# A change to a kernel

A Trainium2 kernel in raw Bass. Each change is traced through the code before it is run; then its result is given, and at the end why.

## The inputs

From the reference program:

~~~python
kernel_name = 'mk_decoder_preln_d2_seqx_r8_7d42bb'
~~~

The reference program's inputs, by name, type and shape:

~~~text
x: float32 [2, 512, 128]
ctx_1024: float32 [2, 77, 128]
L0_attn_Wq: float32 [128, 128]
L0_attn_bq: float32 [128]
L0_attn_Wk: float32 [128, 128]
L0_attn_bk: float32 [128]
L0_attn_Wv: float32 [128, 128]
L0_attn_bv: float32 [128]
L0_attn_Wo: float32 [128, 128]
L0_attn_bo: float32 [128]
L0_attn_sample_idx: int32 [256]
L0_xattn_Wq: float32 [128, 128]
L0_xattn_bq: float32 [128]
L0_xattn_Wk: float32 [128, 128]
L0_xattn_bk: float32 [128]
L0_xattn_Wv: float32 [128, 128]
L0_xattn_bv: float32 [128]
L0_xattn_Wo: float32 [128, 128]
L0_xattn_bo: float32 [128]
L0_ffn_router_weight: float32 [16, 128]
L0_ffn_e_bias: float32 [16]
L0_ffn_gate_w: float32 [16, 64, 128]
L0_ffn_up_w: float32 [16, 64, 128]
L0_ffn_down_w: float32 [16, 128, 64]
L0_ffn_sh_gate_w: float32 [128, 128]
L0_ffn_sh_up_w: float32 [128, 128]
L0_ffn_sh_down_w: float32 [128, 128]
L1_attn_w_r: float32 [128, 128]
L1_attn_w_k: float32 [128, 128]
L1_attn_w_v: float32 [128, 128]
L1_attn_w_g: float32 [128, 128]
L1_attn_w_o: float32 [128, 128]
L1_attn_time_maa_k: float32 [128]
L1_attn_time_maa_v: float32 [128]
L1_attn_time_maa_r: float32 [128]
L1_attn_time_maa_g: float32 [128]
L1_attn_time_decay: float32 [16]
L1_attn_time_faaaa: float32 [16]
L1_attn_ln_g: float32 [128]
L1_attn_ln_b: float32 [128]
L1_xattn_W_q: float32 [128, 128]
L1_xattn_b_q: float32 [128]
L1_xattn_W_k: float32 [128, 128]
L1_xattn_b_k: float32 [128]
L1_xattn_W_v: float32 [128, 128]
L1_xattn_b_v: float32 [128]
L1_xattn_W_o: float32 [128, 128]
L1_xattn_b_o: float32 [128]
L1_ffn_router_w: float32 [4, 128]
L1_ffn_rn_g: float32 [128]
L1_ffn_rn_b: float32 [128]
L1_ffn_w1: float32 [4, 128, 256]
L1_ffn_ln_g: float32 [4, 256]
L1_ffn_ln_b: float32 [4, 256]
L1_ffn_w2: float32 [4, 256, 128]
L1_ffn_on_g: float32 [128]
L1_ffn_on_b: float32 [128]
~~~

## The kernel

This version passes the check below. Parts that the changes do not touch are left out, as marked.

~~~python
from contextlib import ExitStack
import concourse.bass as bass
from concourse import mybir
ALU = mybir.AluOpType
ACT = mybir.ActivationFunctionType
AXX = mybir.AxisListType.X
F32 = mybir.dt.float32
BF16 = mybir.dt.bfloat16
F32R = mybir.dt.float32r
I32 = mybir.dt.int32
U32 = mybir.dt.uint32
P = 128
D = 128
B, S = 2, 512
T = B * S
NT = T // P
CB = S // P
H, HD = 16, 8
# ... lines 19 to 21 left out
G = H // 4
NC = 77
NCP = NC + 1
HK = H * NC
NB = -(-HK // P)
VW = D + H
# ... lines 28 to 41 left out
WA = ["a_q", "a_k", "a_v", "a_o"]
WB = ["x0_q", "x0_k", "x0_v", "x0_o", "x1_q", "x1_k", "x1_v", "x1_o"]
WR = ["w_r", "w_k", "w_v", "w_g", "w_o"]
def build(nc, x, sidx, consts, small, selx, bdx, cols, rows, wa, wb, ctxt, wm, rw, wr, tdrow, urow, w1, w2, rwf, ebias, out):
    with ExitStack() as ctx:
        def sb(name, shape, dt=F32):
            return ctx.enter_context(nc.sbuf_tensor(name, shape, dt))
        made = {}
        def s(name):
            if name not in made:
                made[name] = ctx.enter_context(nc.semaphore(name))
            return made[name]
        ps = ctx.enter_context(nc.psum_tensor("ps", [P, 8, 512], F32))
        cst = sb("cst", [P, 6 * P + 512])
        ident, ones, inv_s = cst[:, 0:P], cst[:, P:2 * P], cst[:, 2 * P:3 * P]
# ... lines 57 to 78 left out
        ur = sb("ur", [P, H])
# ... lines 80 to 85 left out
        def w(n):
            for names, t in ((WA, wa_sb), (WB, wb_sb), (WR, wr_sb)):
                if n in names:
                    i = names.index(n)
                    return t[:, i * P:(i + 1) * P]
# ... lines 91 to 98 left out
        QT = big[:, 7168:8192].rearrange("p (b n) -> p b n", b=B)
# ... lines 100 to 108 left out
        Qh_f, Qh = sb2("Qh", [P, B, S])
        Ql_f, Ql = sb2("Ql", [P, B, S])
        Qp_f, Qp = sb2("Qp", [P, G, T])
        bd_f, bd = sb2("bd", [P, 4096])
        sel4 = sb("sel4", [P, 4, G * P], F32R)
        QH, QL, KH, KL = range(4)
        terms = {QH: slice(0, 2), QL: slice(2, 4), KH: slice(0, 4, 2), KL: slice(1, 4, 2)}
        Kxh2 = sb("Kxh2", [P, B * NS], F32R)
        Kxl2 = sb("Kxl2", [P, B * NS], F32R)
        Kbd = sb("Kbd", [P, 2, B, KP])
        Vst = sb("Vst", [P, 2, B, 3, P])
        headsum = sb("headsum", [P, 3, 32])
        indT = sb("indT", [P, KP], F32R)
        mxp = sb("mxp", [P, B, CB, P])
        mneg = sb("mneg", [P, B, S], F32R)
        bkm = sb("bkm", [P, 2, 4])
        gm = sb("gm", [P, 4])
        ctx4 = big[:, 0:B * KP].rearrange("p (b n) -> p b n", b=B)
        Wtab = sb("Wtab", [P, H, P])
        rpow = sb("rpow", [P, P])
        kpow = sb("kpow", [P, P])
        lamr = sb("lamr", [P, P])
        lamc = sb("lamc", [P, 4])
        def xchunk(c, src):
            return src[:, c // CB, (c % CB) * P:(c % CB + 1) * P]
        def xnchunk(c):
            return xnT[:, c // CB, 1 + (c % CB) * P:1 + (c % CB + 1) * P]
        block = ctx.enter_context(nc.Block())
# ... lines 137 to 144 stand in the diff
        OH = bd[:, :].rearrange("p (c n) -> p c n", c=NT)
        OHT = big[:, 4096:8192].rearrange("p (c n) -> p c n", c=NT)
        ohs = aux[:, 0:1024].rearrange("p (c n) -> p c n", c=CB)
        xsamp = aux[:, 1024:1536].rearrange("p (b n) -> p b n", b=B)
        KsT = aux[:, 1536:2048].rearrange("p (b n) -> p b n", b=B)
        Qbd = aux[:, 1024:2048].rearrange("p (b h n) -> p b h n", b=B, h=H)
        Pa = aux[:, 2048:3072].rearrange("p (i n) -> p i n", i=2)
        PTa = aux[:, 3072:4096].rearrange("p (i n) -> p i n", i=2)
        sidx_i = aux[:, 3072:3072 + NS].bitcast(I32)
        sidx_f = aux[:, 3072 + NS:3072 + 2 * NS]
        kbar = sb("kbar", [P, B])
        kbarbd = sb("kbarbd", [P, B, H])
        Mx = sb("Mx", [P, CB, B, H])
        MT = attnT[0:32, :, :]
        v8 = sb("v8", [32, SLOTS])
        idx = sb("idx", [32, SLOTS], U32)
        idxf = sb("idxf", [32, SLOTS])
        idxT = sb("idxT", [32, 32])
        idxcol = sb("idxcol", [P, 8])
        diag = [Kxh2[0:32, :], Kxl2[0:32, :]]
        ones_r = sb("ones_r", [32, P], F32R)
        Vmb = sb("Vmb", [P, B, D])
        Vmc = sb("Vmc", [P, B])
        nmx = sb("nmx", [P, 8])
        nb = sb("nb", [P, 8])
        rsum = sb("rsum", [P, 8])
        rinv = sb("rinv", [P, 8])
        dgt = attnT[:, 1, 0:256].rearrange("p (n d) -> p n d", n=8)
# ... lines 173 to 182 left out
        rt = aux[:, 2048:2560].rearrange("p (c n) -> p c n", c=NT)
        masked = sb("masked", [P, NT, E + 4])
        struck = sb("struck", [P, NT, E + 4])
        top8 = sb("top8", [P, NT, 8])
        rank = sb("rank", [P, NT, E])
        den = sb("den", [P, NT])
        comb = bd_f[:, 2560:3584].rearrange("p (c q n) -> p c q n", c=NT, q=4)
        combT = aux[:, 3072:4096].rearrange("p (b n) -> p b n", b=B)
        pairsel = sb("pairsel", [P, 2 * P])
        hs = [Qp_f[:, i // 2, (i % 2) * S:(i % 2 + 1) * S] for i in range(8)] + [bd_f[:, 0:S]] + \
             [big[:, 4096 + i * S:4096 + (i + 1) * S] for i in range(8)] + [bd_f[:, 2048:2048 + S]]
        GU_BANK = ((0, 2), (1, 3), (6, 7))
        W_BANK = (1, 3, 0, 2)
        wmix = sb("wmix", [P, 4, 2, P])
        mixc = sb("mixc", [P, 4])
        spare = sb("spare", [P, 1])
        Rbd = bd_f[:, :].rearrange("p (b j t) -> p b j t", b=B, j=4)
        KTr = Ql_f
        Pr = big[:, 4096:8192].rearrange("p (i h t) -> p i h t", i=2, h=H)
        Rw = aux[:, 0:1024].rearrange("p (b n) -> p b n", b=B)
        Ktm = aux[:, 1024:2048].rearrange("p (c n) -> p c n", c=NT)
        GT = aux[:, 2048:3072].rearrange("p (b n) -> p b n", b=B)
        Vx = big[:, 0:4096].rearrange("p (i h n) -> p i h n", i=2, h=H)
        gv = sb("gv", [P, B, CB * H])
        gn = sb("gn", [P, B, CB * H])
        gy = sb("gy", [P, B, CB * H])
        gx = [attnT[:, 0, :], KT[:, 0, :]]
        yc = aux[:, 3072:4096].rearrange("p (b n) -> p b n", b=B)
# ... lines 211 to 216 stand in the diff
               Qp_f[:, :, :].rearrange("p g t -> p (g t)")[:, 0:2 * FE * FH])]
        hn = [hn[0][:, c, :] for c in range(CB)] + [hn[1 + c // 2][:, c % 2, :] for c in range(CB)]
        hidT = [big[:, 4096:8192].rearrange("p (k n) -> p k n", k=8), aux[:, :].rearrange("p (k n) -> p k n", k=8)]
        otm = bd_f[:, 2048:3072].rearrange("p (c n) -> p c n", c=NT)
        rank_parts = [bd_f[:, o:o + 128].rearrange("p (c a b) -> p c a b", c=NT, a=FE) for o in (3072, 3200)]
        HB = (0, 2, 6)
        def F_DONE(n):
            return FE * n
        fsm = sb("fsm", [P, NT, FE])
        fw = sb("fw", [P, NT, FE])
        f1 = sb("f1", [P, NT])
        f2 = sb("f2", [P, NT])
        lg = sb("lg", [P, NT, FE])
        rwgb = sb("rwgb", [P, 2 * FE])
        fst = sb("fst", [P, FE, 6])
        fmv = sb("fmv", [P, NT, FE, 2])
        fve = sb("fve", [P, NT, FE])
        frs = sb("frs", [P, NT, FE])
        fnm = sb("fnm", [P, NT, FE])
        @block.sync
        def _(sp):
            sp.dma_start(x_tm[:, 0:CB, :], x_v[:, 0:CB, :]).then_inc(s("x_in0"), 16)
            sp.dma_start(cst[:, 0:P], consts[:, 0:P]).then_inc(s("in_id"), 16)
            sp.dma_start(x_tm[:, CB:NT, :], x_v[:, CB:NT, :]).then_inc(s("x_in1"), 16)
            sp.dma_start(sm[:, :], small).then_inc(s("in_first"), 16)
            sp.dma_start(sidx_i, sidx).then_inc(s("in_first"), 16)
            sp.dma_start(wa_sb[:, :], wa).then_inc(s("in_attn"), 16)
            sp.dma_start(colsb[:, :], cols).then_inc(s("in_attn"), 16)
# ... lines 245 to 273 left out
        def _(pe):
            mm, tr = nc.tensor.matmul, nc.tensor.transpose
            def keep_warm(n, bank, cols=512):
                for _ in range(n):
                    mm(ps[:, bank, 0:cols], const16[:, 0:P], const16[:, 0:cols], start=True, stop=True)
            def turn_batch(k, b, bank):
                for j in range(CB):
                    pe.wait_ge(s("xn"), NT * k + CB * b + j + 1)
                    i = tr(ps[:, bank, j * P:(j + 1) * P], xn_tm[:, CB * b + j, :], ident)
                i.then_inc(s("xnT_ps"), 1)
            def ln_transpose(k, sem="xn", out_sem="xnT_ps", bank=6):
                for b in range(B):
                    for j in range(CB):
                        pe.wait_ge(s(sem), NT * k + CB * b + j + 1)
                        i = tr(ps[:, bank + b, j * P:(j + 1) * P], xn_tm[:, CB * b + j, :], ident)
                    i.then_inc(s(out_sem), 1)
            pe.wait_ge(s("filled"), 1)
# ... lines 291 to 295 left out
            def a_queries(b):
                pe.wait_ge(s("xnT"), b + 1)
                mm(ps[:, 4 + b, :], w("a_q"), xnT[:, b, 1:S + 1], start=True, stop=True).then_inc(s("a_q_ps"), 1)
# ... lines 299 to 303 left out
                pe.wait_ge(s("xsamp"), b + 1)
                mm(ps[:, 2 + b, 0:NS], w("a_k"), xsamp[:, b, :], start=True, stop=True).then_inc(s("ks_ps"), 1)
            a_queries(0)
            pe.wait_ge(s("ohs"), 1)
            a_sample(0)
            turn_batch(0, 1, 5)
            keep_warm(2, 3)
            a_sample_keys(0)
            a_sample(1)
            keep_warm(3, 3)
            def pre_groups():
                for i, (l, kind) in enumerate(PRE_ORDER):
                    if i:
                        pe.wait_ge(s("pre"), i)
                    if kind == "k":
                        r = mm(ps[:, 6, 0:B * NCP], w(f"x{l}_k"), ctxT[:, :, :].rearrange("p b n -> p (b n)"),
                               start=True, stop=True)
                    else:
                        pe.wait_ge(s("ctxrep"), 1)
                        for c in range(3):
                            r = mm(ps[0:CW, 6, c * P:(c + 1) * P], ctx4[:, kind, c * CW:(c + 1) * CW], w(f"x{l}_v"),
                                   start=True, stop=True)
                    r.then_inc(s("pre_ps"), 1)
                    yield
            pre = pre_groups()
            def a_pack(m):
                b, g = m // G, m % G
                pe.wait_ge(s("a_ql"), b + 1)
# ... lines 332 to 340 stand in the diff
                if m:
                    pe.wait_ge(s("a_bd"), 2 * m)
                for g in (2 * gg, 2 * gg + 1):
                    o = ps[:, 7, (g % 2) * NS:(g % 2 + 1) * NS]
                    mm(o, sel4[:, KH, g * P:(g + 1) * P], Ksh[:, b, :], start=True, stop=False)
                    i = mm(o, sel4[:, KL, g * P:(g + 1) * P], Ksl[:, b, :], start=False, stop=True)
                i.then_inc(s("a_kp_ps"), 1)
            def a_key_columns(b):
                pe.wait_ge(s("a_bd"), 4) if b == 0 else pe.wait_ge(s("a_k"), 1)
                mm(ps[:, 7, :], w("a_k"), xnT[:, b, 1:S + 1], start=True, stop=True).then_inc(s("a_k_ps"), 1)
            def a_value_rows(b):
                pe.wait_ge(s("a_bd"), 6) if b == 0 else pe.wait_ge(s("a_v"), 1)
                for j in range(CB):
                    i = mm(ps[:, 7, j * P:(j + 1) * P], xnchunk(CB * b + j), w("a_v"), start=True, stop=True)
                i.then_inc(s("a_v_ps"), 1)
            pe.wait_ge(s("sel"), 1)
            a_keys(0)
            a_pack(0)
            a_queries(1)
            a_sample_keys(1)
            groups = 0
            for n in range(B * G * CB):
                m, j = n // CB, n % CB
                b, g = m // G, m % G
                pair = 2 * (n % 3)
                if j == 0:
                    pe.wait_ge(s("a_bd"), m + 1)
                    pe.wait_ge(s("a_qp"), m + 1)
                if n == 0:
                    pe.wait_ge(s("xsamp"), 2)
                if n == 1:
                    pe.wait_ge(s("ks"), 2)
                if n == 2:
                    pe.wait_ge(s("a_q"), 2)
                if n >= 3:
                    pe.wait_ge(s("mx"), n - 2)
                for v in range(2):
                    i = mm(ps[:, pair + v, :], Qp[:, g, b * S + j * P:b * S + (j + 1) * P],
                           bda[:, m % 4, 2 * v:2 * v + 2, :], start=True, stop=True)
                i.then_inc(s("as_ps"), 1)
                if n % 4 == 0 and m + 1 < B * G:
                    if groups:
                        pe.wait_ge(s("pre"), groups)
                    a_pack(m + 1)
                elif n in KEYS_AT:
                    if n == KEYS_AT[1]:
                        pe.wait_ge(s("a_k"), 2)
                    if n == KEYS_AT[2]:
                        pe.wait_ge(s("a_v"), 2)
                    a_keys(1 + KEYS_AT.index(n))
                elif n in COLUMNS_AT:
                    a_key_columns(COLUMNS_AT.index(n))
                elif n in ROWS_AT:
                    a_value_rows(ROWS_AT.index(n))
                elif n in PRE_AT:
                    if groups == 0:
                        pe.wait_ge(s("in_ctx"), 16 * 9)
# ... lines 398 to 426 stand in the diff
                for c in range(CB):
                    mm(ps[:, 2, 256 + b:257 + b], V_tm[:, CB * b + c, :], inv_s[:, 0:1], start=(c == 0), stop=False)
                mm(ps[:, 2, 256 + b:257 + b], row("a_bv")[0:1, :], ones[0:1, 0:1], start=False, stop=True).then_inc(s("vm_ps"), 1)
            keep_warm(18, 5)
            pe.wait_ge(s("ones_r"), 1)
            for b in range(B):
                pe.wait_ge(s("diag"), b + 1)
                mm(ps[:, b, :], ones_r[:, :], diag[b], start=True, stop=True).then_inc(s("ib_ps"), 1)
# ... lines 435 to 440 stand in the diff
                    i = mm(ps[:, 2 + b, :], Ql[:, b, c * P:(c + 1) * P], OH[:, CB * b + c, :], start=False, stop=(c == CB - 1))
                i.then_inc(s("qs_ps"), 1)
            def a_output(b):
                pe.wait_ge(s("a_at"), b + 1)
                for c in range(CB * b, CB * b + CB):
                    i = mm(ps[:, 6 + b, (c % CB) * P:(c % CB + 1) * P], xchunk(c, attnT), w("a_o"), start=True, stop=True)
                i.then_inc(s("a_op_ps"), 1)
            NG = B * G
            for n in range(NG + 3):
                if n < NG:
                    b, g = n // G, n % G
                    if n == 0:
                        selected_queries(0)
                    pe.wait_ge(s("qbd"), b + 1)
                    pe.wait_ge(s("a_exp"), n - 1) if n >= 2 else pe.wait_ge(s("oh"), n + 1)
                    mm(ps[:, n % 2, :], Qbd[:, b, 4 * g:4 * g + 4, :].rearrange("p h n -> p (h n)"), KT[:, b, :],
                       start=True, stop=True).then_inc(s("ag_ps"), 1)
                if n == 0:
                    selected_queries(1)
                m = n - 1
                if 0 <= m < NG:
                    b, g = m // G, m % G
                    pe.wait_ge(s("a_exp"), m + 1)
                    pe.wait_ge(s("pta"), m - 1) if m >= 2 else pe.wait_ge(s("qbd"), m + 1)
                    for c in range(CB):
                        i = tr(ps[:, 2 + m % 2, c * P:(c + 1) * P], Pa[:, m % 2, c * P:(c + 1) * P], ident)
                    i.then_inc(s("pta_ps"), 1)
# ... lines 468 to 488 left out
            def context(l, k, pairs):
# ... lines 490 to 495 left out
                pe.wait_ge(s("pre"), 3 * l + 1)
                def natural(b, r):
# ... lines 498 to 501 left out
                    elif b == 0:
                        pe.wait_ge(s("x_mx"), done + r - len(pairs) + 1)
                    elif r == 0:
                        pe.wait_ge(s("x_qt"), 2 * l + 2)
                        pe.wait_ge(s("x_mx"), done - 2)
                    elif r == 1:
# ... lines 508 to 514 left out
                def max_transpose(b, j):
                    pe.wait_ge(s("x_mx"), 16 * l + (2 * j + 2 if b == 0 else 16))
                    i = tr(ps[:, MAX_BANK[b], j * P:(j + 1) * P], mxp[:, b, j, :], ident)
# ... lines 518 to 626 left out
            def r_project_rows(b):
# ... lines 628 to 631 left out
                for j in range(CB):
                    i = tr(ps[:, (6, 4)[b], j * P:(j + 1) * P], KTr[:, b, j * P:(j + 1) * P], ident)
# ... lines 634 to 645 left out
            def gate_up(n):
# ... lines 647 to 651 left out
                elif n in (2, 3, 4):
# ... lines 653 to 667 left out
            def down(b, i):
# ... lines 669 to 673 left out
                for c in range(CB):
                    r = mm(ps[:, 6 + b, c * P:(c + 1) * P], hs[n][:, c * P:(c + 1) * P],
                           wm_sb[:, (2 * NM + i) * P:(2 * NM + i + 1) * P], start=(i == NM - 1 and c == 0),
                           stop=(i == NM - 2), skip_group_check=True)
# ... lines 678 to 691 left out
            for c in range(NT):
                i = mm(ps[:, 4, c * E:(c + 1) * E], xnchunk(c), rw_sb[:, 0:E], start=True, stop=True)
# ... lines 694 to 698 left out
            for b in range(B):
                for c in range(CB):
                    i = tr(ps[:, 5 - b, c * P:(c + 1) * P], comb[:, CB * b + c, :, :].rearrange("p q n -> p (q n)"), ident)
# ... lines 702 to 747 left out
            def r_out(c):
                b, j = c // CB, c % CB
                y = ps[:, 6 + b, j * P:(j + 1) * P]
                if j:
                    pe.wait_ge(s("state"), b * (CB - 1) + j)
                    mm(y, St[:, (b * (CB - 1) + j - 1) % 2, :], xchunk(c, Rw), start=False, stop=False, skip_group_check=True)
# ... lines 754 to 757 left out
                for k in range(4):
                    for g in range(G):
                        h, strip = 4 * g + k, slice(32 * g, 32 * g + 32)
                        i = mm(ps[strip, 6 + b, j * P:(j + 1) * P], Vx[:, c % 2, h, strip], Pr[:, c % 2, h, :],
                               start=(j == 0 and k == 0), stop=(k == 3), skip_group_check=True)
# ... lines 763 to 767 left out
            def r_variance(b):
                pe.wait_ge(s("r_sq"), b + 1)
                for j in range(CB):
                    i = mm(ps[:, 6 + b, j * H:(j + 1) * H], sq[:, b, j * P:(j + 1) * P], hmask, start=True, stop=True)
                i.then_inc(s("r_var_ps"), 1)
            def r_spread(b):
                pe.wait_ge(s("r_rs"), b + 1)
                for j in range(CB):
                    i = mm(ps[:, 6 + b, j * P:(j + 1) * P], gx[b][:, j * P:(j + 1) * P],
                           ident, start=True, stop=True)
                i.then_inc(s("r_sp_ps"), 1)
            def r_output(b):
# ... lines 780 to 782 left out
                for c in range(CB * b, CB * b + CB):
                    i = mm(ps[:, 4 + b, (c % CB) * P:(c % CB + 1) * P], xchunk(c, yc), w("w_o"), start=True, stop=True)
# ... lines 785 to 843 left out
            def f_hidden(c):
# ... lines 845 to 847 left out
                for v in range(2):
                    i = mm(ps[:, HB[c % 3] + v, :], xnchunk(c), w1_sb[:, v * 512:(v + 1) * 512], start=True, stop=True)
                i.then_inc(s("f_h_ps"), 1)
            def f_turn(b, qs):
                pe.wait_ge(s("f_hn"), F_DONE(CB * (b + 1)))
                for q in qs:
# ... lines 854 to 858 left out
                    for j in range(CB):
                        i = tr(ps[:, 4 + r % 2, j * P:(j + 1) * P], hn[CB * b + j][:, q * P:(q + 1) * P], ident)
# ... lines 861 to 894 left out
            for c in range(NT):
                mm(ps[:, 4, c * FE:(c + 1) * FE], xnchunk(c), rwgb[:, 0:FE], start=True, stop=True)
# ... lines 897 to 925 left out
        def _(act):
            A = nc.scalar.activation
            def copy_batch(k, b, bank):
                act.wait_ge(s("xnT_ps"), 2 * k + b + 1)
                A(xnT[:, b, 1:S + 1], ps[:, bank, :], ACT.Copy).then_inc(s("xnT"), 1)
            def ln_copy(k):
                for b in range(B):
                    if k == 0 and b == 0:
                        act.wait_ge(s("filled"), 2)
                    act.wait_ge(s("xnT_ps"), 2 * k + b + 1)
                    A(xnT[:, b, 1:S + 1], ps[:, 6 + b, :], ACT.Copy).then_inc(s("xnT"), 1)
            def sample_copy(b):
                act.wait_ge(s("xsamp_ps"), b + 1)
                A(xsamp[:, b, :], ps[:, b, 0:NS], ACT.Copy).then_inc(s("xsamp"), 1)
# ... lines 940 to 942 left out
            def sample_keys_high(b):
                act.wait_ge(s("ks"), b + 1)
                A(Ksh[:, b, :], KsT[:, b, :], ACT.Copy).then_inc(s("ksh"), 1)
            def query_copy_first(b):
                act.wait_ge(s("a_q_ps"), b + 1)
                A(QT[:, b, :], ps[:, 4 + b, :], ACT.Identity, bias=col("a_bq")).then_inc(s("a_q"), 1)
            def query_high(b):
                act.wait_ge(s("a_q"), b + 1)
                A(Qh[:, b, :], QT[:, b, :], ACT.Copy).then_inc(s("a_qh"), 1)
            act.wait_ge(s("filled"), 2)
# ... lines 953 to 962 left out
            def key_blocks(m, vs=(0, 1)):
                act.wait_ge(s("a_kp_ps"), m + 1)
                for v in vs:
                    u = 2 * m + v
                    if u >= 4:
                        act.wait_ge(s("as_ps"), CB * (u - 3))
                    for j in range(4):
                        i = A(bda[:, u % 4, j, :], ps[:, 7, v * NS:(v + 1) * NS], ACT.Copy, scale=quad[:, j:j + 1])
                    i.then_inc(s("a_bd"), 1)
            def query_rows(m):
                act.wait_ge(s("a_pk_ps"), m + 1)
                A(Qp[:, m % G, (m // G) * S:(m // G + 1) * S], ps[:, 6, :], ACT.Copy).then_inc(s("a_qp"), 1)
            def key_columns(b):
                act.wait_ge(s("a_k_ps"), b + 1)
                A(KT[:, b, :], ps[:, 7, :], ACT.Identity, bias=col("a_bk")).then_inc(s("a_k"), 1)
            def value_rows(b):
                act.wait_ge(s("a_v_ps"), b + 1)
                A(V_tm[:, CB * b:CB * b + CB, :], ps[:, 7, :].rearrange("p (c d) -> p c d", c=CB), ACT.Copy).then_inc(s("a_v"), 1)
            key_blocks(0, (0,))
            query_rows(0)
            sample_keys(1)
            query_copy_first(1)
            key_blocks(0, (1,))
            sample_keys_high(1)
            query_high(1)
            def pre_copies():
                for i, (l, kind) in enumerate(PRE_ORDER):
                    act.wait_ge(s("pre_ps"), i + 1)
                    if kind == "k":
                        act.wait_ge(s("bkm"), 2)
                        src = ps[:, 6, 0:B * NCP].rearrange("p (b n) -> p b n", b=B)[:, :, 0:NC]
                        for j in range(4):
                            r = A(Kbd[:, l, :, j * NC:(j + 1) * NC], src, ACT.Identity, scale=gm[:, j:j + 1], bias=bkm[:, l, j:j + 1])
                    else:
                        r = A(Vst[0:CW, l, kind, :, :], ps[0:CW, 6, 0:3 * P].rearrange("p (c n) -> p c n", c=3), ACT.Copy)
                    r.then_inc(s("pre"), 1)
                    yield
            pre = pre_copies()
            for n in range(B * G * CB):
# ... lines 1002 to 1008 stand in the diff
                elif n in ROWS_AT:
# ... lines 1010 to 1019 stand in the diff
                    A(lamc[:, 0:1], col("td"), ACT.Exp).then_inc(s("lam"), 1)
                if n == 13:
                    act.wait_ge(s("lam_ok"), 4)
# ... lines 1023 to 1033 stand in the diff
            for i, (wn, mn) in enumerate((("w_r", "maa_r"), ("w_k", "maa_k"), ("w_v", "maa_v"), ("w_g", "maa_g"))):
                o = COL[mn] - COL["maa_k"]
                A(wmix[:, i, 0, :], w(wn), ACT.Copy, scale=mixc[:, o:o + 1]).then_inc(s("wmix"), 1)
                A(wmix[:, i, 1, :], w(wn), ACT.Copy, scale=col(mn)).then_inc(s("wmix"), 1)
            act.wait_ge(s("vm_ps"), B)
            A(Vmb[:, :, :].rearrange("p b d -> p (b d)"), ps[:, 2, 0:2 * P], ACT.Copy).then_inc(s("vm"), 1)
            A(Vmc[:, :], ps[:, 2, 256:256 + B], ACT.Copy).then_inc(s("vm"), 1)
            def attended(b):
                act.wait_ge(s("ao_ps"), b + 1)
                A(attnT[:, b, :], ps[:, 6 + b, :], ACT.Identity, bias=Vmc[:, b:b + 1]).then_inc(s("a_at"), 1)
            for n in range(B * G + 1):
                if n < B * G:
                    act.wait_ge(s("nb"), n + 1)
                    if n >= 2:
                        act.wait_ge(s("pta_ps"), n - 1)
                    A(Pa[:, n % 2, :], ps[:, n % 2, :], ACT.Exp, bias=nb[:, n:n + 1], scale=ASCALE,
                      accum_out=rsum[:, n:n + 1]).then_inc(s("a_exp"), 1)
                m = n - 1
                if m >= 0:
                    act.wait_ge(s("pta_ps"), m + 1)
                    if m >= 2:
                        act.wait_ge(s("pva_ps"), m - 1)
                    A(PTa[:, m % 2, :], ps[:, 2 + m % 2, :], ACT.Copy).then_inc(s("pta"), 1)
                if n == B * G - 2:
                    attended(0)
            attended(1)
            def query_copy(l, b, bank):
                act.wait_ge(s("x_q_ps"), 2 * l + b + 1)
                A(QTx[:, b, :], ps[:, bank, :], ACT.Identity, bias=col(f"x{l}_bq")).then_inc(s("x_qt"), 1)
            def context(l):
                def negative_max(b):
                    act.wait_ge(s("x_mt_ps"), 2 * l + b + 1)
                    A(mneg[:, b, :], ps[:, MAX_BANK[b], :], ACT.Copy, scale=-1.0).then_inc(s("x_mneg"), 1)
                if l == 0:
                    act.wait_ge(s("in_sel"), 16)
                    for q in range(4):
                        i = A(pairsel[32 * q:32 * q + E, :].rearrange("p (v n) -> p v n", v=2),
                              sel_sb[0:E, :].rearrange("p (v q n) -> p v q n", v=2, q=4)[:, :, q, :], ACT.Copy)
# ... lines 1072 to 1099 left out
            for b in range(B):
                act.wait_ge(s("cT_ps"), b + 1)
                A(combT[:, b, :], ps[:, 5 - b, :], ACT.Copy).then_inc(s("combT"), 1)
# ... lines 1103 to 1105 left out
            def r_blocks(b, h):
                ts = slice(h * 256, (h + 1) * 256)
                act.wait_ge(s("r_pj_ps"), 4 * b + 1)
                for j in range(4):
                    i = A(Rbd[:, b, j, ts], ps[:, 4, ts], ACT.Copy, scale=gm[:, j:j + 1])
                i.then_inc(s("rbd"), 1)
            def r_keys(b):
                act.wait_ge(s("r_pj_ps"), 4 * b + 2)
                A(KTr[:, b, :], ps[:, (5, 7)[b], :], ACT.Copy).then_inc(s("r_kt"), 1)
            def r_values(b):
                act.wait_ge(s("r_pj_ps"), 4 * b + 4)
                A(V_tm[:, CB * b:CB * b + CB, :], ps[:, 7, :].rearrange("p (c d) -> p c d", c=CB),
                  ACT.Copy).then_inc(s("r_vt"), 1)
# ... lines 1119 to 1121 left out
            def r_sum(b):
                act.wait_ge(s("y_ps"), 4 * CB * (b + 1))
                A(yc[:, b, :], ps[:, 6 + b, :], ACT.Copy).then_inc(s("r_y"), 1)
# ... lines 1125 to 1128 left out
            A(rwgb[:, 0:FE], rw_sb[:, E:E + FE], ACT.Copy, scale=col("rn_g")).then_inc(s("rwgb"), 1)
            A(rwgb[:, FE:2 * FE], rw_sb[:, E:E + FE], ACT.Copy, scale=col("rn_b")).then_inc(s("rwgb"), 1)
# ... lines 1131 to 1182 left out
        def _(dve):
# ... lines 1184 to 1200 left out
            def ln_norm(k, b):
                dve.wait_ge(s("rstd"), 2 * k + b + 1)
                for c in range(CB * b, CB * b + CB):
                    V.tensor_scalar(xn_tm[:, c, :], x_tm[:, c, :], mv[:, c, 0:1], rstd[:, c:c + 1],
                                    ALU.subtract, ALU.mult).then_inc(s("xn"), 1)
            def add_residual(bank, b, sem, ops):
                dve.wait_ge(s(ops), b + 1)
                cs = slice(CB * b, CB * b + CB)
                V.tensor_tensor(x_tm[:, cs, :], ps[:, bank, :].rearrange("p (c d) -> p c d", c=CB), x_tm[:, cs, :],
                                ALU.add).then_inc(s(sem), CB)
# ... lines 1211 to 1221 left out
            V.tensor_copy(indT[:, 0:4 * NC].rearrange("p (j n) -> p j n", j=4),
                          gm[:, :].unsqueeze(2).broadcast_to([P, 4, NC])).then_inc(s("gm"), 1)
            dve.wait_ge(s("in_attn"), 16 * 2)
            for l in range(2):
                V.tensor_scalar(bkm[:, l, :], gm[:, :], col(f"x{l}_bk"), None, ALU.mult).then_inc(s("bkm"), 1)
            def query_low(b):
                dve.wait_ge(s("a_qh"), b + 1)
                V.tensor_tensor(Ql[:, b, :], QT[:, b, :], Qh[:, b, :].bitcast(F32), ALU.subtract).then_inc(s("a_ql"), 1)
            def sample_keys_low(b):
                dve.wait_ge(s("ksh"), b + 1)
                V.tensor_tensor(Ksl[:, b, :], KsT[:, b, :], Ksh[:, b, :].bitcast(F32), ALU.subtract).then_inc(s("ksl"), 1)
            def sample_mean(b):
                link(V.reduce_sum(kbar[:, b:b + 1], KsT[:, b, :], AXX))
                V.tensor_scalar(kbarbd[:, b, :], hmask, kbar[:, b:b + 1], 1.0 / NS, ALU.mult, ALU.mult).then_inc(s("kbar"), 1)
            query_low(0)
            sample_keys_low(0)
            sample_mean(0)
            for n in range(B * G * CB):
                m, j = n // CB, n % CB
                b, g = m // G, m % G
                pair = 2 * (n % 3)
                if n == 3:
                    sample_keys_low(1)
                if n == 4:
                    query_low(1)
                if n == 5:
                    sample_mean(1)
                dve.wait_ge(s("as_ps"), n + 1)
# ... lines 1250 to 1262 stand in the diff
            for r in range(4):
                cur, nxt = MT[:, r % 2, :], MT[:, 1 - r % 2, :]
                v = v8[:, 8 * r:8 * r + 8]
                link(V.max(v, cur))
                i = V.max_index(idx[:, 8 * r:8 * r + 8], v, cur)
                if r == 3:
                    link(i)
                else:
                    link(V.match_replace(nxt, v, cur, NEG))
            link(V.tensor_copy(idxf[:, :], idx[:, :]))
            for b in range(B):
                V.tensor_tensor(diag[b].rearrange("p (h n) -> p h n", h=H), idxf[:, :].unsqueeze(1).broadcast_to([32, H, SLOTS]),
                                ident[0:32, H * b:H * (b + 1)].unsqueeze(2).broadcast_to([32, H, SLOTS]),
                                ALU.mult).then_inc(s("diag"), 1)
            link(V.transpose(idxT[:, :], idxf[:, :]))
            for j in range(4):
                i = V.tensor_copy(idxcol[32 * j:32 * j + 32, :], idxT[:, j::4])
            link(i)
            def place(n):
                V.tensor_scalar(OHT[:, n, :], iota_row, idxcol[:, n:n + 1], None, ALU.is_equal).then_inc(s("oht"), 1)
            def one_hot(b, cs):
                dve.wait_ge(s("ib_ps"), b + 1)
                for c in cs:
                    i = V.tensor_scalar(OH[:, CB * b + c, :], ps[:, b, :], iota_pc[:, c:c + 1], None, ALU.is_equal)
                if cs[-1] == CB - 1:
                    i.then_inc(s("oh"), 1)
            def query_blocks(b):
                dve.wait_ge(s("qs_ps"), b + 1)
                V.scalar_tensor_tensor(out=Qbd[:, b, :, :], in0=ps[:, 2 + b, :].rearrange("p (h n) -> p h n", h=H),
                                       scalar=col("a_bq"), in1=hmask.unsqueeze(2).broadcast_to([P, H, SLOTS]),
# ... lines 1293 to 1297 left out
            for n in range(B * G + 2):
# ... lines 1299 to 1311 left out
                if m >= 0:
# ... lines 1313 to 1317 left out
                    link(V.scalar_tensor_tensor(out=dgt[:, m, :], in0=ps[:, 4 + m % 2, 0:32], scalar=rinv[:, m:m + 1],
                                                in1=Vmb[:, b, 32 * g:32 * g + 32], op0=ALU.mult, op1=ALU.subtract))
# ... lines 1320 to 1399 left out
            def rank_of(vals, cnt, dst, before, t1, t2):
# ... lines 1401 to 1407 left out
                link(V.reduce_sum(dst, t1, AXX))
# ... lines 1409 to 1431 left out
            dve.wait_ge(s("filled"), 5)
# ... lines 1433 to 1436 left out
            def add_bonus(h):
                V.scalar_tensor_tensor(out=Wtab[:, h, :], in0=ident, scalar=ur[:, h:h + 1], in1=Wtab[:, h, :],
# ... lines 1439 to 1481 left out
            def r_variance(b):
                dve.wait_ge(s("r_var_ps"), b + 1)
                V.tensor_scalar(gv[:, b, :], ps[:, 6 + b, 0:CB * H], 1.0 / HD, 64e-5, ALU.mult, ALU.add).then_inc(s("r_var"), 1)
            def r_scale(b):
# ... lines 1486 to 1490 left out
                wide = [P, CB * H, HD]
# ... lines 1492 to 1599 left out
            V.tensor_tensor(fsm[:, :, :], lg[:, :, :], f1[:, :].unsqueeze(2).broadcast_to([P, NT, FE]),
                            ALU.subtract).then_inc(s("fsub"), 1)
# ... lines 1602 to 1623 left out
            def last_layernorm(b):
# ... lines 1625 to 1635 left out
                for c in cs:
                    i = V.tensor_scalar(otm[:, c, :], otm[:, c, :], mv[:, c, 0:1], rstd[:, c:c + 1], ALU.subtract, ALU.mult)
# ... lines 1638 to 1650 left out
                if e < FE - 1:
                    link(i)
                else:
                    i.then_inc(s("f_cmb"), CB)
            last_layernorm(0)
            for e in range(FE):
                combine_expert(e)
            last_layernorm(1)
        @block.gpsimd
        def _(pool):
            Gp = nc.gpsimd
            def inv_std(k):
                for b in range(B):
                    pool.wait_ge(s("veps"), 2 * k + b + 1)
                    sl = slice(CB * b, CB * b + CB)
                    Gp.tensor_tensor(rstd[:, sl], veps[:, sl], half[:, 0:CB], ALU.pow).then_inc(s("rstd"), 1)
            def with_bias(k, name):
                for b in range(B):
                    pool.wait_ge(s("xn"), NT * k + CB * (b + 1))
                    sl = slice(CB * b, CB * b + CB)
                    Gp.tensor_tensor(x_tm[:, sl, :], x_tm[:, sl, :], row(name).unsqueeze(1).broadcast_to([P, CB, D]),
                                     ALU.add).then_inc(s("xb"), 1)
            def repeat_context():
                for b in range(B):
                    Gp.tensor_copy(ctx4[:, b, 0:4 * NC].rearrange("p (h n) -> p h n", h=4),
                                   ctxT[:, b, 0:NC].unsqueeze(1).broadcast_to([P, 4, NC]))
                Gp.memset(ctx4[:, :, 4 * NC:KP], 0.0).then_inc(s("ctxrep"), 1)
            def prepare_blocks():
# ... lines 1679 to 1686 stand in the diff
                    pool.wait_ge(s("vb"), 2 * l + b + 1)
                    v = v.rearrange("p c (g n) -> p c g n", g=G)
                    Gp.tensor_tensor(v, v, headsum[0:CW, :, :].unsqueeze(2).broadcast_to([CW, 3, G, 32]), ALU.mult).then_inc(s("vbdx"), 1)
            Gp.memset(half[:, :], -0.5).then_inc(s("filled"), 1)
            Gp.memset(xnT[:, :, 0:1], 0.0).then_inc(s("filled"), 1)
            Gp.memset(sel4[:, :, :].bitcast(F32), 0.0).then_inc(s("filled"), 1)
            pool.wait_ge(s("filled"), 1)
            inv_std(0)
            pool.wait_ge(s("in_id"), 16)
            pool.wait_ge(s("filled"), 3)
            for t, where in terms.items():
                i = Gp.tensor_copy(sel4[:, t, :].rearrange("p (h t d) -> p h t d", t=4, d=HD)[:, :, where, :],
                                   ident.rearrange("p (h d) -> p h d", d=HD).unsqueeze(2).broadcast_to([P, H, 2, HD]))
            i.then_inc(s("sel"), 1)
            pool.wait_ge(s("in_cst"), 16)
# ... lines 1702 to 1707 stand in the diff
            pool.wait_ge(s("lam"), 2)
            Gp.tensor_scalar(lamr[:, :], lamr[:, :], 3.0e38, None, ALU.min).then_inc(s("lam_ok"), 1)
            Gp.tensor_scalar(lamc[:, 0:1], lamc[:, 0:1], 3.0e38, None, ALU.min).then_inc(s("lam_ok"), 1)
            pool.wait_ge(s("lam_ok"), 2)
            Gp.tensor_scalar(lamc[:, 1:2], lamc[:, 0:1], -1.0, None, ALU.mult).then_inc(s("lam_ok"), 2)
            Gp.tensor_tensor(Wtab[:, :, :], gapT.unsqueeze(1).broadcast_to([P, H, P]),
# ... lines 1714 to 1723 stand in the diff
            Gp.memset(comb[:, :, :, E:32], 0.0).then_inc(s("filled"), 1)
            Gp.memset(Vx[:, :, :, :], 0.0).then_inc(s("filled"), 1)
            inv_std(2)
            inv_std(3)
            pool.wait_ge(s("filled"), 5)
            for c in range(NT):
                pool.wait_ge(s("r_vt"), c // CB + 1)
                if c >= 2:
                    pool.wait_ge(s("y_ps"), 4 * (c - 1))
                o = 2048 * (c % 2)
                Gp.tensor_copy(big[:, o:o + H * (P + HD)].rearrange("p (h n) -> p h n", h=H)[:, :, 0:HD],
                               V_tm[:, c, :].rearrange("p (h d) -> p h d", h=H)).then_inc(s("vx"), 1)
            inv_std(4)
            pool.wait_ge(s("x_mx"), 16 + 2)
            with_bias(4, "x1_bo")
            def f_root(c):
                pool.wait_ge(s("f_ve"), c + 1)
                Gp.tensor_tensor(frs[:, c, :], fve[:, c, :], half[:, 0:FE], ALU.pow).then_inc(s("f_rs"), 1)
            def inv_std_batch(k, b):
                pool.wait_ge(s("veps"), 2 * k + b + 1)
                sl = slice(CB * b, CB * b + CB)
                Gp.tensor_tensor(rstd[:, sl], veps[:, sl], half[:, 0:CB], ALU.pow).then_inc(s("rstd"), 1)
            inv_std_batch(5, 0)
            f_root(0)
            inv_std_batch(5, 1)
            f_root(1)
            f_root(2)
            pool.wait_ge(s("f_v2"), 1)
            Gp.tensor_tensor(f2[:, :], f2[:, :], half[:, 0:NT], ALU.pow).then_inc(s("f_r2"), 1)
# ... lines 1753 to 1756 left out
def kernel(**inputs):
# ... lines 1758 to 1774 left out
    small = side([(p[:, None] // HD == np.arange(H)[None, :]).astype(f),
# ... lines 1776 to 1820 left out
~~~

## The check

Each version is built for the chip and then run in the instruction-level simulator with its race detector on. The run must end, and the outputs must be finite and agree with the reference within bounds. A version can fail by a data race, a semaphore race, a deadlock, NaN or inf, wrong values, a read of memory that it has not written, or a refusal by the build. The simulator fills memory that was never written with NaN and refuses most reads of bytes that still belong to an earlier tile.

## Change 1, to the kernel above

~~~diff
--- before.py
+++ after.py
@@ -137,8 +137,9 @@
         x_v = x.rearrange("b (c p) d -> p (b c) d", p=P)
         out_v = out.rearrange("b (c p) d -> p (b c) d", p=P)
         PRE_ORDER = [(l, kind) for l in range(2) for kind in ("k", 0, 1)]
-        KEYS_AT, PRE_AT, QROWS_AT = (3, 11, 19), (10, 14, 18, 21, 22, 25), (26, 29)
-        COLUMNS_AT, ROWS_AT, MEAN_AT = (7, 9), (15, 17), 27
+        KEYS_AT, PRE_AT = (3, 11, 19), (10, 14, 18, 21, 25, 27)
+        COLUMNS_AT, ROWS_AT, MEAN_AT = (7, 9), (15, 17), (29, 31)
+        Q_BANK = (4, 0)
         bda = bd[:, :].rearrange("p (i j n) -> p i j n", i=4, j=4)
         Ksh = Kxh2[:, :].rearrange("p (b n) -> p b n", b=B)
         Ksl = Kxl2[:, :].rearrange("p (b n) -> p b n", b=B)
@@ -211,6 +212,7 @@
         St = sb("St", [P, 2, D])
         Um = sb("Um", [P, D])
         w128 = lamc[:, 2:3]
+        neg_ident = sb("neg_ident", [P, P])
         sq = xn_tm[:, :, :].rearrange("p (b c) d -> p b (c d)", b=B)
         hn = [t.rearrange("p (c n) -> p c n", n=FE * FH) for t in
               (big[:, 0:4096], Wtab[:, :, :].rearrange("p h n -> p (h n)"),
@@ -332,9 +334,14 @@
                 mm(ps[:, 6, :], sel4[:, QH, g * P:(g + 1) * P], Qh[:, b, :], start=True, stop=False)
                 mm(ps[:, 6, :], sel4[:, QL, g * P:(g + 1) * P], Ql[:, b, :], start=False, stop=True).then_inc(s("a_pk_ps"), 1)
             def q_rows(b):
+                pe.wait_ge(s("mx"), B * G * CB - 2 + b)
                 for j in range(CB):
-                    i = mm(ps[:, 6, j * P:(j + 1) * P], xnchunk(CB * b + j), w("a_q"), start=True, stop=True)
+                    i = mm(ps[:, Q_BANK[b], j * P:(j + 1) * P], xnchunk(CB * b + j), w("a_q"), start=True, stop=True)
                 i.then_inc(s("a_qt_ps"), 1)
+            def q_residue(b):
+                pe.wait_ge(s("a_qth"), b + 1)
+                mm(ps[:, Q_BANK[b], :], neg_ident[:, :], Qh[:, b, :].bitcast(F32), start=False, stop=True,
+                   skip_group_check=True).then_inc(s("a_qt_ps"), 1)
             def a_keys(m):
                 b, gg = m // 2, m % 2
                 pe.wait_ge(s("ksl"), b + 1)
@@ -398,29 +405,25 @@
                     pe.wait_ge(s("a_qp"), m + 2)
                     next(pre)
                     groups += 1
-                elif n == MEAN_AT:
+                elif n in MEAN_AT:
+                    h = MEAN_AT.index(n)
                     pe.wait_ge(s("a_bd"), 2 * G)
                     pe.wait_ge(s("kbar"), B)
-                    for c in range(NT):
-                        i = mm(ps[:, 7, c * H:(c + 1) * H], xchunk(c, QT), kbarbd[:, c // CB, :], start=True, stop=True)
+                    for c in range(CB * h, CB * h + CB):
+                        i = mm(ps[:, 7, c * H:(c + 1) * H], xchunk(c, QT), kbarbd[:, h, :], start=True, stop=True)
                     i.then_inc(s("mean_ps"), 1)
-                elif n in QROWS_AT:
-                    b = QROWS_AT.index(n)
-                    if b == 0:
-                        pe.wait_ge(s("a_qp"), B * G)
-                        pe.wait_ge(s("pre"), 6)
-                    else:
-                        pe.wait_ge(s("a_qtl"), b)
-                    q_rows(b)
             pe.wait_ge(s("in_cst"), 16)
             pe.wait_ge(s("in_rows"), 16)
-            pe.wait_ge(s("mx"), B * G * CB - 2)
-            keep_warm(9, 5)
+            pe.wait_ge(s("filled"), 4)
+            pe.wait_ge(s("pre"), 6)
+            q_rows(0)
+            q_rows(1)
             pe.wait_ge(s("m"), 1)
-            pe.wait_ge(s("a_qtl"), B)
             for c in range(CB):
                 i = tr(ps[0:32, 6, c * P:(c + 1) * P], Mx[:, c, :, :].rearrange("p b h -> p (b h)"), ident)
             i.then_inc(s("mT_ps"), 1)
+            q_residue(0)
+            q_residue(1)
             for b in range(B):
                 for c in range(CB):
                     mm(ps[:, 2, b * P:(b + 1) * P], inv_s, V_tm[:, CB * b + c, :], start=(c == 0), stop=(c == CB - 1))
@@ -435,6 +438,7 @@
             keep_warm(10, 5)
             pe.wait_ge(s("vm"), B)
             def selected_queries(b):
+                pe.wait_ge(s("a_qtl"), B)
                 pe.wait_ge(s("oh"), b + 1)
                 for c in range(CB):
                     mm(ps[:, 2 + b, :], Qh[:, b, c * P:(c + 1) * P], OH[:, CB * b + c, :], start=(c == 0), stop=False)
@@ -1002,7 +1006,7 @@
                 m = n // CB
                 if n % 4 == 0 and m + 1 < B * G:
                     query_rows(m + 1)
-                elif n in KEYS_AT:
+                elif n in KEYS_AT[:2]:
                     key_blocks(1 + KEYS_AT.index(n))
                 elif n in COLUMNS_AT:
                     key_columns(COLUMNS_AT.index(n))
@@ -1010,10 +1014,8 @@
                     value_rows(ROWS_AT.index(n))
                 elif n in PRE_AT:
                     next(pre)
-                elif n in QROWS_AT:
-                    b = QROWS_AT.index(n)
-                    act.wait_ge(s("a_qt_ps"), b + 1)
-                    A(Qh[:, b, :], ps[:, 6, :], ACT.Copy).then_inc(s("a_qth"), 1)
+                if n in (20, 21):
+                    key_blocks(3, (n - 20,))
                 if n == 5:
                     act.wait_ge(s("in_ctx"), 16 * 9)
                     A(lamr[:, :], tdr[:, :], ACT.Exp).then_inc(s("lam"), 1)
@@ -1023,11 +1025,19 @@
                     A(rpow[:, :], trow, ACT.Exp, scale=lamc[:, 1:2]).then_inc(s("tabs"), 1)
                     A(kpow[:, :], lamr[:, :], ACT.Exp, scale=ncol).then_inc(s("tabs"), 1)
                     A(w128, lamc[:, 1:2], ACT.Exp, scale=float(P)).then_inc(s("tabs"), 1)
-                if n == 23:
+                if n == 16:
                     act.wait_ge(s("gap"), 1)
                     A(Wtab[:, :, :], Wtab[:, :, :], ACT.Exp, scale=-1.0).then_inc(s("wexp"), 1)
+            def q_copy(dst, b, k, sem):
+                act.wait_ge(s("a_qt_ps"), k + 1)
+                A(dst[:, b, :], ps[:, Q_BANK[b], :], ACT.Copy).then_inc(s(sem), 1)
+            act.wait_ge(s("a_qp"), B * G)
+            q_copy(Qh, 0, 0, "a_qth")
             act.wait_ge(s("mT_ps"), 1)
             A(MT[:, 0, :], ps[0:32, 6, :], ACT.Copy).then_inc(s("mT"), 1)
+            q_copy(Qh, 1, 1, "a_qth")
+            q_copy(Ql, 0, 2, "a_qtl")
+            q_copy(Ql, 1, 3, "a_qtl")
             act.wait_ge(s("in_last"), 16 * 2)
             A(mixc[:, :], colsb[:, COL["maa_k"]:COL["maa_k"] + 4], ACT.Copy, scale=-1.0, bias=1.0).then_inc(s("mixc"), 1)
             act.wait_ge(s("mixc"), 1)
@@ -1250,13 +1260,9 @@
                 V.tensor_reduce(Mx[:, j, b, 4 * g:4 * g + 4],
                                 ps[:, pair:pair + 2, :].rearrange("p v (h n) -> p (v h) n", n=NS),
                                 AXX, ALU.max).then_inc(s("mx"), 1)
-                if n - 2 in QROWS_AT:
-                    q = QROWS_AT.index(n - 2)
-                    dve.wait_ge(s("a_qth"), q + 1)
-                    V.tensor_tensor(Ql[:, q, :], ps[:, 6, :], Qh[:, q, :].bitcast(F32), ALU.subtract).then_inc(s("a_qtl"), 1)
             dve.wait_ge(s("in_cst"), 16)
             dve.wait_ge(s("mx"), 4 * NT)
-            dve.wait_ge(s("mean_ps"), 1)
+            dve.wait_ge(s("mean_ps"), 2)
             V.tensor_tensor(Mx[:, :, :, :], Mx[:, :, :, :],
                             ps[:, 7, 0:NT * H].rearrange("p (b c h) -> p c b h", b=B, c=CB), ALU.subtract).then_inc(s("m"), 1)
             dve.wait_ge(s("mT"), 1)
@@ -1679,8 +1685,8 @@
                 Gp.memset(mxp[:, :, :, :], 0.0)
                 Gp.memset(indT[:, 4 * NC:KP].bitcast(F32), 0.0)
                 Gp.memset(Kbd[:, :, :, 4 * NC:KP], 0.0).then_inc(s("x_init"), 1)
-            def value_blocks(l):
-                for b in range(B):
+            def value_blocks(l, bs=(0, 1)):
+                for b in bs:
                     pool.wait_ge(s("pre"), 3 * l + 2 + b)
                     v = Vst[0:CW, l, b, :, :]
                     Gp.tensor_tensor(v, v, row(f"x{l}_bv")[0:CW].unsqueeze(1).broadcast_to([CW, 3, P]), ALU.add).then_inc(s("vb"), 1)
@@ -1702,6 +1708,7 @@
             Gp.tensor_copy(ones_r[:, :], ones[0:32, :]).then_inc(s("ones_r"), 1)
             pool.wait_ge(s("in_ctx"), 16 * 9)
             repeat_context()
+            Gp.tensor_scalar(neg_ident[:, :], ident, -1.0, None, ALU.mult).then_inc(s("filled"), 1)
             prepare_blocks()
             pool.wait_ge(s("in_rows"), 16)
             pool.wait_ge(s("in_first"), 16 * 2)
@@ -1714,10 +1721,10 @@
                              lamr[:, ::HD].unsqueeze(2).broadcast_to([P, H, P]), ALU.mult).then_inc(s("gap"), 1)
             with_bias(0, "a_bo")
             value_blocks(0)
-            value_blocks(1)
             pool.wait_ge(s("wexp"), 1)
             Gp.tensor_tensor(Wtab[:, :, :], Wtab[:, :, :], causal.unsqueeze(1).broadcast_to([P, H, P]),
                              ALU.mult).then_inc(s("wmask"), 1)
+            value_blocks(1)
             inv_std(1)
             pool.wait_ge(s("x_mx"), 2)
             with_bias(1, "x0_bo")
~~~

### Trace

1. The hunks, in order.
- Constants: `KEYS_AT, PRE_AT` lose `QROWS_AT`; `PRE_AT` becomes (10,14,18,21,25,27), `MEAN_AT` (29,31), and `Q_BANK = (4, 0)` is new.
- `neg_ident` is a new [128,128] F32 tensor, 512 bytes per partition.
- PE: `q_rows` writes bank 4 or 0. The new `q_residue` accumulates into the same bank.
- PE loop: means run in two halves in bank 7, and the query rows leave the loop.
- PE tail: waits on `filled` 4 and `pre` 6; `keep_warm(9,5)` is gone.
- PE `selected_queries`: waits on `a_qtl`.
- ACT loop: `key_blocks(3)` is split over n=20 and 21, and the Wtab Exp moves to n=16.
- ACT tail: four `q_copy` calls read banks 4 and 0 and write Qh and Ql.
- DVE: the Ql subtract is removed, and `mean_ps` is awaited at 2.
- Pool: `value_blocks` takes `bs`; the `neg_ident` write increments `filled`; `value_blocks(1)` moves after the Wtab mask.

2. Does the pre schedule still have six steps? There are six `PRE_AT` entries, and PE and ACT use the same list. At n=25, m=6, `a_qp` is awaited at 8, and `a_pack(7)` was issued at n=24. At n=27, `pre` 5 is awaited inside the generator. The last copy gives `pre` 6, awaited before bank 6 receives the Mx transposes. Closed.

3. Can the split of `key_blocks(3)` starve PE? `a_keys(3)` is issued at n=19. On ACT, u=6 waits `as_ps` 12 and u=7 waits `as_ps` 16. PE at n=20 to 23 (m=5) needs `a_bd` 6, which blocks 0 to 2 supply. At n=24 it needs 7 and at n=28 it needs 8. `bda[:, 2]` is overwritten after m=2 has finished (12 scores), and `bda[:, 3]` after m=3 (16). No cycle and no overwrite.

4. Means: n=29 fills bank 7 columns 0:64 and n=31 fills 64:128, both after `a_bd` 8. DVE reads after `mean_ps` 2. Each matmul is a single complete group, so clearing written bits does no harm. Closed.

5. Are banks 4 and 0 free for `q_rows`? With 32 score trips, n=29 uses pair 4,5 and n=30 uses pair 0,1. `pe.wait_ge(s("mx"), B * G * CB - 2 + b)` is 30 for b=0, covering n=29, and 31 for b=1, covering n=30. Both are exact. Trip n=31 occupies banks 2,3. `keep_warm(18,5)` in bank 5 comes later. Closed on entry.

6. Does `filled` keep its meaning? Before: half 1, xnT 2, sel4 3, comb 4, Vx 5. Now `neg_ident` is 4, comb 5, Vx 6. PE's wait for 4 is right for `neg_ident`. Pool's `wait_ge(s("filled"), 5)` no longer covers the Vx memset before the copies into it. Those copies also wait `r_vt`, which seems to depend on a layer norm whose `rstd` comes from `inv_std(3)`, issued after that memset on Pool. The lines joining the layers are left out. DVE's wait for 5 still covers comb, but its user is left out. This stays a weakness, not the verdict.

7. Does the hand-off around Qh and Ql deadlock? PE increments `a_qt_ps` to 1 and 2, then waits `m`, transposes, and waits `a_qth` 1 and 2. ACT copies Qh0 at count 1, copies MT after `mT_ps`, copies Qh1, then awaits 3 and 4. DVE's `m` needs only `mx` 32 and `mean_ps` 2. Every wait has a source that precedes it. The packs, old readers of Qh and Ql, are finished by `a_qp` 8. No deadlock.

8. Does `q_residue` add to what `q_rows` left? `q_rows` issues four matmuls with `start=True` into one bank, columns 0:128 through 384:512. The Trainium skill's PSUM page says a `first_mm` write clears the written bits of the whole 2 KiB bank over the quadrants touched, leaving the data. After j=0 the bits of 0:128 are set; j=1 clears them and sets 128:256; after j=3 only 384:512 are set. The residue uses `start=False` over all 512 columns, so it overwrites 0:384 with -Qh and adds only in 384:512. The copied Ql is then -Qh for chunks 0 to 2, and `selected_queries` sums Qh and Ql to zero there. The values are finite and wrong. By contrast, `r_out` limits its start flag to `j == 0 and k == 0`. This is a certain numerical fault.

9. Are banks 4 and 0 released before their next writers? The last reader of bank 0 is ACT's `q_copy(Ql, 1, 3, "a_qtl")`, reading `ps[:, Q_BANK[b], :]` with b=1. The next writer is PE: `mm(ps[:, b, :], ones_r[:, :], diag[b], start=True, stop=True)` with b=0, that is bank 0, all 128 partitions.
Before it PE waits `a_qth` 2, `ones_r` 1 and `diag` 1. The count `a_qth` 2 marks the Qh1 copy, before the Ql copies.

10. Could `diag` carry the missing order? DVE reaches `diag` after `dve.wait_ge(s("mT"), 1)`, the max rounds and the index cast, linked among themselves. ACT increments `mT` at the MT copy, which precedes both Ql copies in its queue. `ones_r` comes from Pool much earlier. The `vm` wait would pass ACT's Ql copies, but it stands after the `ib_ps` matmuls. `a_qtl` is awaited only in `selected_queries`, later still. The old code waited `a_qtl` B before the transposes, and that wait was removed. Nothing orders ACT's bank 0 read with PE's write. The warm-up matmuls and the DVE rounds make it likely to land late, but they are delay and not an ordering. The PSUM page asks for a semaphore guard per bank × quadrant.

11. Bank 4 after the copies: its next printed use is the attention product at `ps[:, 4 + m % 2]`, behind `selected_queries` and its `a_qtl` wait. Closed. `neg_ident` and the bitcast Qh are both F32 in SBUF, legal matmul operands.

12. Wtab at n=16: `gap` needs `lam` from n=5 and `lam_ok`, with no later ACT work. `value_blocks(1)` after `wexp` waits `pre` 5 and 6, which ACT supplies in its loop. The `vb` order is unchanged. Closed.

13. Two faults stand. The unordered pair on bank 0 is present on every schedule by its semaphores and is met while the kernel runs. The overwritten residue appears only when outputs are compared. The forecast is a data race reported between ACT's last Ql copy and the first index-broadcast matmul; if the detector were silent there, wrong values would follow.

Verdict before the run: it fails with a data race (chance of passing: 3 in 100).

### Result

The version failed with a data race.

~~~text
PsumBankConflict: PSUM bank conflict (core 0): PE WRITE(ps) and the earlier Activation READ(ps) both use PSUM bank 0, partitions 0-31, and nothing orders them: the earlier instruction is Activation instruction #79 and engine PE is only synchronized with Activation instructions through #77.
Prior Instruction I-2196 : ACT Activation wait:S[a_qt_ps]>=4 out=[dt.float32r@Ql_set+512:[[1024, 128], [1, 512]]] in=[dt.float32@ps_set:[[4096, 128], [1, 512]], 0, 1, 0] func=ActivationFunctionType.Copy  update:S[a_qtl]++1
Current Instruction I-430 :  PE Matmult wait:S[diag]>=1 out=[dt.float32@ps_set:[[4096, 128], [1, 512]]] in=[dt.float32r@Kxh2_set:[[512, 32], [1, 512]], dt.float32r@ones_r_set:[[128, 32], [1, 128]]] start_tensor_calc=True stop_tensor_calc=True tile_size=(32, 128) tile_position=(0, 0)  update:S[ib_ps]++1
~~~

## Trying a fix

Steps 9 and 10 name the race: I-2196, Activation #79, adding to `a_qtl`, reads bank 0; I-430 overwrites it, PE knowing only #77. PE needs `a_qtl` 2 beforehand. Step 8's start flags need mending too, and step 6's old `filled` counts can be restored; `ones_r` can carry `neg_ident`.

~~~diff
--- before.py
+++ after.py
@@ -337,5 +337,6 @@
                 pe.wait_ge(s("mx"), B * G * CB - 2 + b)
                 for j in range(CB):
-                    i = mm(ps[:, Q_BANK[b], j * P:(j + 1) * P], xnchunk(CB * b + j), w("a_q"), start=True, stop=True)
+                    i = mm(ps[:, Q_BANK[b], j * P:(j + 1) * P], xnchunk(CB * b + j), w("a_q"), start=(j == 0), stop=True,
+                           skip_group_check=True)
                 i.then_inc(s("a_qt_ps"), 1)
             def q_residue(b):
@@ -415,5 +416,5 @@
             pe.wait_ge(s("in_cst"), 16)
             pe.wait_ge(s("in_rows"), 16)
-            pe.wait_ge(s("filled"), 4)
+            pe.wait_ge(s("ones_r"), 2)
             pe.wait_ge(s("pre"), 6)
             q_rows(0)
@@ -432,4 +433,5 @@
                 mm(ps[:, 2, 256 + b:257 + b], row("a_bv")[0:1, :], ones[0:1, 0:1], start=False, stop=True).then_inc(s("vm_ps"), 1)
             keep_warm(18, 5)
+            pe.wait_ge(s("a_qtl"), B)
             pe.wait_ge(s("ones_r"), 1)
             for b in range(B):
@@ -1709,5 +1711,5 @@
             pool.wait_ge(s("in_ctx"), 16 * 9)
             repeat_context()
-            Gp.tensor_scalar(neg_ident[:, :], ident, -1.0, None, ALU.mult).then_inc(s("filled"), 1)
+            Gp.tensor_scalar(neg_ident[:, :], ident, -1.0, None, ALU.mult).then_inc(s("ones_r"), 1)
             prepare_blocks()
             pool.wait_ge(s("in_rows"), 16)
~~~

The `a_qtl` wait puts both Ql copies before the first index broadcast, and both residues are issued earlier, so it cannot deadlock. With one start per bank the residue adds in all four chunks. `filled` regains its old counts, and `ones_r` reaches 2 from Pool alone. What remains is a fault in left-out lines, such as another user of `ones_r`, or a small loss of accuracy in the fp32 residue; both look unlikely. Chance of passing: 86 in 100.

The patched version passed the check.

The run confirms that the race is gone and that the outputs agree in the simulator; it was not run on a chip. The patch cures the fault. The broadcasts now wait for both Ql copies, and the `a_qtl` wait left in `selected_queries` is redundant. No run tested the start-flag or the `ones_r` hunk alone; the latter assumes no conflicting user of `ones_r` in left-out lines.

## Why change 1 failed

The deciding rule is in the message and in the Trainium skill's PSUM page: two engines on one bank and quadrant need a semaphore between them. Before the change the query rows used bank 6, and PE waited `a_qtl` B before its transposes.

For the second fault the same page gives the rule: a start flag clears the written bits of the whole bank on the quadrants it touches, so a later matmul without the flag adds there only to pieces written by the last matmul flagged on those quadrants or after it.

A chip does not stall on a collision; if the two accesses overlap it raises `PSUM_COLLISION` and the reader can get wrong data. Whether they would overlap in time was not run.

The trace in hindsight. The forecast before the first run was right. Steps 9 and 10 decided it, naming both instructions, the bank and the missing wait.

Step 7, "DVE's `m` needs only `mx` 32 and `mean_ps` 2", is false: DVE also waits `in_cst` 16 first. No cycle follows.

Step 8 was not isolated: the failing run stopped at the race, and the patched version mends both faults at once. By the PSUM page the wrong values follow from the old flags.

Step 6 leaned on left-out lines. The patched version restores the old `filled` counts. Step 11 also rested on partly unprinted bank 4 users.

To carry over. When a PSUM hand-off moves to another bank and its wait moves later, list every next writer of that bank and check that a wait orders it after the last reader, through a semaphore raised by that reader or by a later compute instruction or drain of its engine; an earlier copy's semaphore or warm-up matmuls do not do so. Where a later matmul must add to several column pieces of one bank, check that no start flag in that bank and its quadrants comes between the write of a piece and the matmul that adds to it; here that leaves the flag on the first piece only.
